# A change to a kernel

A Trainium2 kernel in raw Bass for eight cores. Each change is traced through the code before it is run; then its result is given, and at the end why.

## The inputs

The reference program's inputs, by name, type and shape, before any split over the cores:

~~~text
x: float32 [4, 512, 128]
ctx_768: float32 [4, 77, 96]
mask_BxS2_bk0: bool [4, 77]
mask_BxS2_bf1: bool [4, 77]
L0_attn_A_log: float32 [64]
L0_attn_WB: float32 [64, 128]
L0_attn_WC: float32 [128, 64]
L0_attn_D: float32 [128]
L0_attn_Wg: float32 [64, 128]
L0_attn_bg: float32 [64]
L0_attn_Wout: float32 [128, 128]
L0_attn_bout: float32 [128]
L0_attn_gamma: float32 [128]
L0_attn_beta: float32 [128]
L0_xattn_Wq: float32 [128, 128]
L0_xattn_Wk: float32 [96, 128]
L0_xattn_Wv: float32 [96, 128]
L0_xattn_Wo: float32 [128, 128]
L0_ffn_k0: bool [256, 512]
L0_ffn_k1: bool [512, 512]
L0_ffn_k2: bool [512, 128]
L0_ffn_s0: float32 []
L0_ffn_s1: float32 []
L0_ffn_s2: float32 []
L1_attn_Wk: float32 [128, 128]
L1_attn_bk: float32 [128]
L1_attn_Wv: float32 [128, 128]
L1_attn_bv: float32 [128]
L1_attn_ln_g: float32 [128]
L1_attn_ln_b: float32 [128]
L1_attn_Wo: float32 [128, 128]
L1_attn_bo: float32 [128]
L1_xattn_Wq: float32 [128, 1024]
L1_xattn_Wk: float32 [96, 1024]
L1_xattn_Wv: float32 [96, 1024]
L1_xattn_Wo: float32 [1024, 128]
L1_xattn_bo: float32 [128]
L1_ffn_w_router: float32 [128, 8]
L1_ffn_wi: float32 [8, 128, 512]
L1_ffn_wo: float32 [8, 512, 128]
L2_attn_ln1_w: float32 [128]
L2_attn_ln1_b: float32 [128]
L2_attn_q_w: float32 [128, 128]
L2_attn_q_b: float32 [128]
L2_attn_k_w: float32 [128, 128]
L2_attn_k_b: float32 [128]
L2_attn_v_w: float32 [128, 128]
L2_attn_v_b: float32 [128]
L2_attn_o_w: float32 [128, 128]
L2_attn_o_b: float32 [128]
L2_attn_ln2_w: float32 [128]
L2_attn_ln2_b: float32 [128]
L2_attn_fc_w: float32 [512, 128]
L2_attn_fc_b: float32 [512]
L2_attn_proj_w: float32 [128, 512]
L2_attn_proj_b: float32 [128]
L2_xattn_ln_x_g: float32 [96]
L2_xattn_ln_x_b: float32 [96]
L2_xattn_ln_l_g: float32 [128]
L2_xattn_ln_l_b: float32 [128]
L2_xattn_qn_g: float32 [64]
L2_xattn_kn_g: float32 [64]
L2_xattn_Wq: float32 [128, 128]
L2_xattn_Wkv: float32 [256, 96]
L2_xattn_Wlkv: float32 [256, 128]
L2_xattn_Wo: float32 [128, 128]
L2_xattn_bo: float32 [128]
L2_ffn_W1: float32 [8, 128, 512]
L2_ffn_b1: float32 [8, 512]
L2_ffn_W2: float32 [8, 512, 128]
L2_ffn_b2: float32 [8, 128]
L2_ffn_Wr: float32 [128, 8]
L2_ffn_br: float32 [8]
L3_attn_w_qkv: float32 [384, 128]
L3_attn_w_r1: float32 [128, 128]
L3_attn_b_r1: float32 [128]
L3_attn_w_r2: float32 [1, 128]
L3_attn_b_r2: float32 [1]
L3_attn_w_out: float32 [128, 128]
L3_attn_b_out: float32 [128]
L3_xattn_Wq: float32 [128, 128]
L3_xattn_Wk: float32 [96, 128]
L3_xattn_Wv: float32 [96, 128]
L3_xattn_Wo: float32 [128, 128]
L3_ffn_w_gate: float32 [512, 128]
L3_ffn_w_up: float32 [512, 128]
L3_ffn_w_down: float32 [128, 512]
~~~

## The kernel

This version passes the check below. Parts that the changes do not touch are left out, as marked.

~~~python
from contextlib import ExitStack
import concourse.bass as bass
from concourse import mybir
F32 = mybir.dt.float32
BF16 = mybir.dt.bfloat16
F32R = mybir.dt.float32r
U8 = mybir.dt.uint8
I32 = mybir.dt.int32
ALU = mybir.AluOpType
ACT = mybir.ActivationFunctionType
AX = mybir.AxisListType
CORES = 8
B, T, D = 4, 512, 128
P = 128
SIGNALS = 54
NT = T // P
# ... lines 17 to 23 left out
FC = FF // P
# ... lines 25 to 29 left out
ALL, SERVED = (REF, OWN, REF_MATE, OWN_MATE), (REF, OWN)
# ... lines 31 to 86 left out
        self.L = range(len(X))
        per = 8 // len(X)
        self.ps = [k.psum[:, per * j:per * (j + 1), :] for j in self.L]
class Net:
    def __init__(self, nc, stack, dram):
        self.nc, self.stack, self.dram = nc, stack, dram
        self.w, self.loaded, self.group = {}, {}, {}
        self.layer_no = 0
        for group, columns in WEIGHTS.items():
# ... lines 96 to 110 left out
        self.psum = stack.enter_context(nc.psum_tensor("psum", [P, 8, 512], F32))
# ... lines 112 to 122 left out
        self.ident16 = self.sb("ident_bf16", [P, P], BF16)
# ... lines 124 to 128 left out
        self.unseen = self.sb("unseen_bf16", [P, 4, P], BF16)
# ... lines 130 to 148 left out
    def sb(self, name, shape, dtype=F32):
        return self.stack.enter_context(self.nc.sbuf_tensor(name, shape, dtype))
    def sem(self, name):
        return self.stack.enter_context(self.nc.semaphore(name))
# ... lines 153 to 156 left out
        self.group[group] = tile
# ... lines 158 to 168 left out
        for group in groups:
# ... lines 170 to 174 left out
    def tmp(self, name, shape, dtype=F32):
        return self.layer.enter_context(self.nc.sbuf_tensor(f"{name}_{self.layer_no}", shape, dtype))
LN_SIGNALS = " ln_var ln_rs"
def variances(dve, c, S, src, st, n_rows, tiles, L, eps=None, first=None, twice=False):
# ... lines 179 to 208 left out
def normalise(dve, S, src, out, st, done, L, n_rows=P, tiles=NT, base=0):
    for j in L:
        dve.wait_ge(S["ln_rs"], base + j + 1)
# ... lines 212 to 215 left out
def vector_layernorm(dve, c, S, src, out, st, done, L, n_rows=P, tiles=NT, base=0, eps=None):
    variances(dve, c, S, src, st, n_rows, tiles, L, eps)
    normalise(dve, S, src, out, st, done, L, n_rows, tiles, base)
def pool_layernorm(k, pool, S, st, L, n_rows=P, tiles=NT, base=0):
    for j in L:
# ... lines 221 to 233 stand in the diff
        self.ready_from, self.tile_scale, self.y_at, self.turned = ready_from, tile_scale, y_at, turned
        self.in_sbuf, self.row, self.y_sb = in_sbuf, row, y_sb
        self.width = io.nt * P
        self.Y = ([v[:, 0:self.width].rearrange("p (t n) -> p t n", t=io.nt) for v in yT] if yT is not None else
                  [k.tmp(f"tail_y{j}", [P, io.nt, D])[:, :, :] for j in io.L])
    def add_bias(self, pool):
        for j in self.io.L:
            x = self.io.X[j][:, :, :]
            pool.tensor_tensor(x, x, rep(self.row, 1, self.io.nt), ALU.add).then_inc(self.S["tail_bias"], 1)
    def scalar(self, act):
        S, io = self.S, self.io
        if self.via is not None and not self.in_sbuf:
            for j in io.L:
                act.wait_ge(S[self.ready], self.ready_from + j + 1)
                act.activation(self.yT[j][:, 0:self.width], io.ps[j][:, self.via, 0:self.width], ACT.Identity,
                               bias=self.bias, scale=1.0).then_inc(S["tail_yT_sb"], 1)
        if self.turned:
            for j in io.L:
                act.wait_ge(S["tail_xT"], j + 1)
                if self.following is not None:
                    gain, shift = self.following[1:]
                    act.activation(io.XT[j], io.ps[j][:, self.bank_x, 0:self.width], ACT.Identity, bias=shift, scale=gain)
                else:
                    act.activation(io.XT[j], io.ps[j][:, self.bank_x, 0:self.width], ACT.Copy)
    def tensor(self, pe):
        k, S, io = self.k, self.S, self.io
        if self.via is not None:
            for j in io.L:
                pe.wait_ge(S["tail_yT_sb"], j + 1)
                for t in range(io.nt):
# ... lines 264 to 269 stand in the diff
                for t in range(io.nt):
                    x = io.X[j][:, t, :] if self.following is None else self.following[0][j][:, t, :]
                    ins = pe.transpose(io.ps[j][:, self.bank_x, t * P:(t + 1) * P], x, k.w["ident"])
                ins.then_inc(S["tail_xT"], 1)
    def vector(self, dve, c):
        S, io = self.S, self.io
        def add(j):
            name, each, before = self.y_at
            if self.y_sb is not None:
                dve.wait_ge(S[self.y_sb[j][1]], self.y_sb[j][2])
            else:
                dve.wait_ge(S[name], before + (j + 1) * each)
            if self.row is not None:
                dve.wait_ge(S["tail_bias"], j + 1)
            y = io.ps[j][:, self.bank, 0:self.width] if self.y_sb is None else self.y_sb[j][0]
# ... lines 285 to 307 left out
        for j in io.L:
            dve.wait_ge(S["ln_rs"], self.base + j + 1)
# ... lines 310 to 320 left out
        pool_layernorm(self.k, pool, self.S, self.st, self.io.L, tiles=self.io.nt, base=self.base)
# ... lines 322 to 326 left out
        self.k, self.S, self.st, self.io, self.y, self.xT = k, S, st, io, y, xT
# ... lines 328 to 344 left out
        S, io, st, Y = self.S, self.io, self.st[j], self.out
# ... lines 346 to 370 left out
        pool_layernorm(self.k, pool, self.S, self.st, [j], tiles=self.io.nt)
# ... lines 372 to 413 left out
    S = k.signals("filled above mixed x_in xT")
    io = k.lanes(ALL)
# ... lines 416 to 480 left out
class KeyTables:
    HG = 4
    GROUPS, WIDE, SC, LC = H // HG, HG * DH, HG * CTX, len(ALL) * CTX
    RUNS = -(-SC // P)
# ... lines 485 to 492 left out
        self.k, self.io, self.S, self.wk, self.wv = k, io, S, wk, wv
# ... lines 494 to 506 left out
        k, S = self.k, self.S
# ... lines 508 to 514 left out
    def copy_projected(self, act):
        k, S = self.k, self.S
        act.wait_ge(S["prep_k"], 1)
        act.activation(self.k_all[:, :], k.psum[:, 3, 0:self.LC], ACT.Copy).then_inc(S["prep_k_sb"], 1)
        act.wait_ge(S["prep_v"], 1)
        act.activation(self.V[:, :, :].rearrange("p j n -> p (j n)"), k.psum[0:CTX, 7, :], ACT.Copy).then_inc(S["prep_v_sb"], 1)
    def pick(self, pe):
        k, S = self.k, self.S
# ... lines 523 to 532 left out
    def copy_keys(self, act):
        for g in range(self.GROUPS):
            act.wait_ge(self.S["prep_picked"], g + 1)
            act.activation(self.keys[:, g, :], self.k.psum[:, 2 * g, 0:self.LC], ACT.Copy).then_inc(self.S["prep_keys"], 1)
    def place(self, pe, b):
        k, S = self.k, self.S
# ... lines 539 to 556 left out
        k, S = self.k, self.S
# ... lines 558 to 562 left out
        k, S = self.k, self.S
# ... lines 564 to 572 left out
        k, S, table = self.k, self.S, self.table
# ... lines 574 to 582 left out
        S = self.S
# ... lines 584 to 589 left out
        k, S, low = self.k, self.S, 64
# ... lines 591 to 604 left out
def l0_state_space(k, io, raw):
    nc, w = k.nc, k.w
    L, ps, X, XT = io.L, io.ps, io.X, io.XT
    S = k.signals("pre gate scanned hT_ps hT h_tok hn hnT_ps hnT y step"
                  + LN_SIGNALS + TAIL_SIGNALS + KeyTables.SIGNALS)
    with k.scratch():
        st = [k.tmp(f"stats{j}", [P, NT, 10]) for j in L]
# ... lines 612 to 615 left out
        gate = [k.tmp(f"gate{p}", [P, T]) for p in pairs]
        states = [k.tmp(f"states{p}", [P, T]) for p in pairs]
# ... lines 618 to 624 stand in the diff
            def _(sp):
                sp.wait_ge(k.contexts_loaded, 16 * (4 + 2 * 2 + 1))
            @block.tensor
            def _(pe):
# ... lines 629 to 641 left out
                for j in L:
                    pe.wait_ge(S["hT"], j + 1)
# ... lines 644 to 688 left out
            def _(dve):
# ... lines 690 to 703 left out
                for j in L:
                    dve.wait_ge(S["hT_ps"], j + 1)
                    dve.scalar_tensor_tensor(out=hT[j][:, :], in0=XT[j][:, :], scalar=D1[:, :],
                                             in1=ps[j][:, 0, :], op0=ALU.mult,
                                             op1=ALU.add).then_inc(S["hT"], 1)
# ... lines 709 to 726 left out
def two_sweep_attention(k, io, wq, wo, group):
    nc, w = k.nc, k.w
    L, X, XT, nt = io.L, io.X, io.XT, io.nt
    T = nt * P
# ... lines 731 to 733 left out
    RUNS = -(-SC // P)
# ... lines 735 to 740 left out
    UNITS = nt * GROUPS
# ... lines 742 to 744 left out
    last = len(L) - 1
    WEIGH_AT, TAKE_AT, BY_TOKEN_AT, DIVIDE_AT, TURN_AT, OUT_AT, PROJECT_AT = 2, 2, 3, 4, 5, 6, 7
    STEPS_AT, TURN_X_AT, X_AT = (8, 9, 10, 10, 12), 13, 14
    S = k.signals("kblock_pool q_in q_ps q_high q_low q_parts2 q_parts3 picked warm "
                  "no_parts scores max high nmax_parts turned nmaxT st exp "
                  "pv taken by_token inv attn attn_ps outT step" + LN_SIGNALS + END_SIGNALS)
    prep = k.prep
    table, keys, one_head, kblock, head_of, VA = prep.table, prep.keys, prep.one_head, prep.kblock, prep.head_of, prep.VA
    bank = lambda n: k.psum[:, n, :]
# ... lines 754 to 763 left out
    def ended(s, at):
        j, rest = divmod(s - at, PER)
        return j - 1 if rest == 0 and 1 <= j <= len(L) else None
# ... lines 767 to 769 left out
    with k.scratch():
        st = [k.tmp(f"stats{j}", [P, nt, 10]) for j in L]
# ... lines 772 to 786 left out
        with nc.Block(no_gpsimd_drain=True) as block:
# ... lines 788 to 799 left out
            def _(pe):
# ... lines 801 to 818 left out
                def maxima(j, u, n):
# ... lines 820 to 827 left out
                    if n < 2:
                        pe.wait_ge(S["q_low"], min(n, last) + 1)
# ... lines 830 to 834 left out
                def turn_maxima(j):
# ... lines 836 to 845 left out
                    ins.then_inc(S["turned"], 1)
                def scores_by_key(s):
# ... lines 848 to 854 left out
                    else:
                        pe.wait_ge(S["q_low"], min(2 + s, last) + 1)
# ... lines 857 to 923 left out
            def _(act):
# ... lines 925 to 939 left out
                for s in range(-LEAD, SLOTS + X_AT + 1):
                    j = turning(s, 2)
                    if j is not None:
                        act.wait_ge(S["turned"], j + 1)
# ... lines 944 to 958 left out
                    if j is not None:
# ... lines 960 to 962 left out
                        act.activation(weighed, k.psum[:, 4:6, 0:T], ACT.Copy).then_inc(S["taken"], 1)
# ... lines 964 to 1012 left out
            def _(pool):
# ... lines 1014 to 1027 left out
                for s in range(-LEAD, SLOTS + X_AT + 1):
                    j = turning(s, 0)
                    if j is not None:
                        pool.wait_ge(S["max"], UNITS * (j + 1))
                        if j >= 2:
                            pool.wait_ge(S["turned"], j - 1)
# ... lines 1034 to 1043 left out
def narrow_attention(k, io, wq, wk, wv, wo, group, mask=None):
# ... lines 1045 to 1047 left out
    L, X, XT, nt = io.L, io.X, io.XT, io.nt
    T = nt * P
# ... lines 1050 to 1056 left out
    RUNS = -(-SC // P)
# ... lines 1058 to 1062 left out
    S = k.signals("padded qT_ps qT masked scores max less exp sums inv norm pT_ps pT wv_ps outT y "
                  "yT step" + LN_SIGNALS + END_SIGNALS)
    bank = lambda n: k.psum[:, n, :]
# ... lines 1066 to 1072 left out
    def ended(s, r):
        j, rest = divmod(s - r, PER)
        return j - 1 if rest == 0 and 1 <= j <= len(L) else None
    Y_AT, YT_AT, TURN_Y_AT, STEPS_AT, TURN_X_AT, X_AT = 7, 8, 9, (10, 11, 12, 13, 15), 17, 18
    last = len(L) - 1
    y_bank = lambda j: bank(0 if j == last else 7)
    with k.scratch():
        st = [k.tmp(f"stats{j}", [P, nt, 10]) for j in L]
# ... lines 1081 to 1087 left out
        yT = k.tmp("yT", [P, T])
# ... lines 1089 to 1093 left out
        with nc.Block(no_gpsimd_drain=True) as block:
            @block.tensor
            def _(pe):
# ... lines 1097 to 1132 left out
                def project(j):
                    pe.wait_ge(S["outT"], j + 1)
                    if 1 <= j < last:
# ... lines 1136 to 1138 left out
                for s in range(-6, U + X_AT + 1):
# ... lines 1140 to 1145 left out
                        weigh(g)
                    if ended(s, Y_AT) is not None:
# ... lines 1148 to 1153 stand in the diff
            def _(act):
                for j in L:
                    act.wait_ge(S["qT_ps"], j + 1)
                    act.activation(qT[j][:, :], bank(4 + j)[:, 0:T], ACT.Copy, scale=float(DH) ** -0.5).then_inc(S["qT"], 1)
                for s in range(-3, U + X_AT + 1):
# ... lines 1159 to 1187 left out
                    if j is not None:
# ... lines 1189 to 1191 left out
                        act.activation(yT[:, :], y_bank(j)[:, 0:T], ACT.Copy).then_inc(S["yT"], 1)
# ... lines 1193 to 1244 left out
def l0_signs(k, io):
    nc, w = k.nc, k.w
    L, XT = io.L, io.XT
    PARTS = 2
    BANKS = 6
    S = k.signals("product high low low_x yT step" + LN_SIGNALS + END_SIGNALS)
    bank = lambda n: k.psum[:, n, :]
# ... lines 1252 to 1265 left out
    def ended(s, turns):
        kind, j, _ = item(s - turns)
        return j if kind == "y" else None
    TURN_Y_AT, STEPS_AT, ROOT_AT, X_AT = 1, (2, 3, 3, 4, 5), 4, 12
    def turned(s, later):
        for j in L:
            if s - later == place[("y", j, 0)] + (11 if j + 4 <= len(L) else 7):
                return j
    with k.scratch():
        st = [k.tmp(f"stats{j}", [P, NT, 10]) for j in L]
        parts = {"x": k.tmp("x_parts", [P, 2, PARTS, 1, T], F32R), "h1": k.tmp("h1_parts", [P, 2, PARTS, FC, T], F32R),
                 "h2": k.tmp("h2_parts", [P, 2, PARTS, FC, T], F32R)}
        yT = k.tmp("yT", [P, T])[:, :]
# ... lines 1279 to 1285 left out
        with nc.Block(no_gpsimd_drain=True) as block:
            @block.tensor
            def _(pe):
                k.have(pe, "const")
                def product(s):
# ... lines 1291 to 1304 left out
                    for c in range(chunks):
                        wait_for_parts(pe, before, j, c)
                        for a in range(PARTS):
# ... lines 1308 to 1317 stand in the diff
            def _(act):
                k.have(act, "vec")
                for s in range(N + X_AT + 1):
# ... lines 1321 to 1329 left out
                    if kind == "y":
# ... lines 1331 to 1333 left out
                        act.activation(yT, y_bank(j), ACT.Copy, scale=k.scale_size[:, 1:2]).then_inc(S["yT"], 1)
                    if turned(s, 1) is not None:
# ... lines 1336 to 1360 left out
    for group in AFTER_L0:
# ... lines 1362 to 1384 left out
class Fold:
    FIRST = (0, 5, 10, H)
    RUNS = -(-H * CTX // P)
# ... lines 1388 to 1403 left out
        self.vo_from = self.qk_from + H
# ... lines 1405 to 1440 left out
def l1_quaternion(k, io, fold):
    nc, w = k.nc, k.w
    L, ps, X, XT = io.L, io.ps, io.X, io.XT
    NQ = NT * D // 4
    S = k.signals("biases conjugated retrieved_dve kv_ps key_in val_in sq norm2 root normed folding folded zeros spaced bound memory n n_ps nT y "
                  "step pool_step" + LN_SIGNALS + TAIL_SIGNALS)
    last = len(L) - 1
    with k.scratch():
        st = [k.tmp(f"stats{j}", [P, NT, 10]) for j in L]
# ... lines 1450 to 1458 left out
        nT = [v[:, :, :].rearrange("p c n -> p (c n)") for v in sq]
# ... lines 1460 to 1466 stand in the diff
            return ap.rearrange("p t (c q) -> p t c q", c=4)
# ... lines 1468 to 1470 left out
        LATE = fold.GROUPS
        fold_bank = lambda n: ps[n % len(L)][:, 1, :]
        with nc.Block(no_gpsimd_drain=True) as block:
            @block.tensor
            def _(pe):
# ... lines 1476 to 1482 left out
                def folds(a, b):
                    for n in range(a, b):
# ... lines 1485 to 1487 left out
                        else:
# ... lines 1489 to 1494 stand in the diff
                    b = bound[j][:, :, :].rearrange("p c (t q) -> p c t q", t=NT)
# ... lines 1496 to 1503 left out
                folds(fold.vo_from, fold.vo_from + fold.GROUPS)
                memory_of(2)
# ... lines 1506 to 1511 stand in the diff
                        for t in range(NT):
# ... lines 1513 to 1523 left out
                folds(fold.chunks - LATE, fold.chunks)
                pe.wait_ge(S["folded"], fold.chunks)
                tail.tensor(pe)
            @block.scalar
            def _(act):
# ... lines 1529 to 1536 left out
                act.activation(fold.spaced_ctx, k.ctxT_all[:, :, :], ACT.Copy).then_inc(S["spaced"], 1)
                def keep(a, b):
                    for n in range(a, b):
                        act.wait_ge(S["folding"], n + 1)
                        fold.keep(act, n, fold_bank(n)).then_inc(S["folded"], 1)
# ... lines 1542 to 1610 left out
            def _(pool):
                c = Chain(pool, S["pool_step"])
                pool.memset(fold.spaced, 0.0).then_inc(S["zeros"], 1)
                k.have(pool, "rows")
                for a, row in enumerate((w["bk1"], w["bv1"])):
                    pool.tensor_copy(biases[:, a, :].rearrange("p (c q) -> p c q", c=4),
                                     row.rearrange("p (q c) -> p c q", c=4)).then_inc(S["biases"], 1)
# ... lines 1618 to 1621 left out
def wide_attention(k, io, fold):
    nc, w = k.nc, k.w
    L, X, XT, nt = io.L, io.X, io.XT, io.nt
    QK, VO, RUNS, FIRST, RUN, GROUPS = fold.QK, fold.VO, fold.RUNS, fold.FIRST, fold.RUN, fold.GROUPS
# ... lines 1626 to 1632 left out
    S = k.signals("padded scores max less exp sums inv norm pT_ps pT "
                  "used y yT step" + LN_SIGNALS + END_SIGNALS)
    bank = lambda n: k.psum[:, n, :]
# ... lines 1636 to 1641 left out
        before = u - PER
        return before + 1 if unit(u)[1] == GROUPS - 1 else before + nt + 1
    def ended(s, at):
        j, rest = divmod(s - at, PER)
        return j - 1 if rest == 0 and 1 <= j <= len(L) else None
# ... lines 1647 to 1650 left out
    with k.scratch():
        st = [k.tmp(f"stats{j}", [P, nt, 10]) for j in L]
# ... lines 1653 to 1657 left out
        yT = k.tmp("yT", [P, T])[:, :]
# ... lines 1659 to 1663 left out
        with nc.Block(no_gpsimd_drain=True) as block:
# ... lines 1665 to 1669 left out
            def _(pe):
# ... lines 1671 to 1690 left out
                def share(g, b):
                    j, hg = divmod(g, GROUPS)
                    i = RUN[hg] + b
                    last = RUNS - 1
# ... lines 1695 to 1699 left out
                    pe.matmul(bank(6 + j % 2), VO[j][0:rows, i * P:(i + 1) * P], pT[0:rows, g % 2, b, :],
                              start=(i == 0), stop=(i == last)).then_inc(S["y" if i == last else "used"], 1)
                pe.wait_ge(S["padded"], 1)
                for s in range(-6, U + 20):
# ... lines 1704 to 1708 left out
                    if 0 <= g < len(L) * GROUPS and b < runs_of[g % GROUPS]:
# ... lines 1710 to 1715 stand in the diff
            def _(act):
                act.activation(early[:, :], w["headmask"], ACT.Exp)
                k.have(act, "vec")
                for s in range(-3, U + 20):
# ... lines 1720 to 1745 left out
                    if j is not None:
# ... lines 1747 to 1749 left out
                        act.activation(yT, bank(6 + j % 2), ACT.Identity, bias=w["xbo1"],
                                       scale=1.0).then_inc(S["yT"], 1)
# ... lines 1752 to 1802 left out
def l1_mixture(k, io, served):
    nc, w = k.nc, k.w
    ps, X, XT, L = io.ps, io.X, io.XT, served.L
# ... lines 1806 to 1809 left out
    S = k.signals("logits less exp masks cum disp taken xin h_ps h eo_ps eo gates gd gd2 ct_ps ct y_tile step"
                  + LN_SIGNALS + TAIL_SIGNALS + TWICE_SIGNALS)
    bank = lambda n: k.psum[:, n, :]
    with k.scratch():
        st = [k.tmp(f"stats{j}", [P, NT, 12]) for j in L]
# ... lines 1815 to 1826 left out
        eo = room[0:CAP, 0:NL * E * D].rearrange("p (l e n) -> p l e n", l=NL, e=E)
# ... lines 1828 to 1834 stand in the diff
        with nc.Block(no_gpsimd_drain=True) as block:
            @block.tensor
            def _(pe):
                k.have(pe, "L1", "L1wi", "L1wo", "const")
                for j in io.L:
                    for t in range(NT):
                        at = (NT * j + t) * E
# ... lines 1842 to 1853 stand in the diff
                    for half in range(2):
# ... lines 1855 to 1888 left out
                for i in range(NB):
# ... lines 1890 to 1899 left out
                    ins.then_inc(S["y_tile"], 1)
                tail.tensor(pe)
            @block.scalar
            def _(act):
# ... lines 1904 to 1918 left out
                for e in range(E):
                    act.wait_ge(S["h_ps"], e + 1)
                    act.activation(hid[:, e, :, :].rearrange("p (a c) n -> p a (c n)", a=2),
                                   k.psum[:, 4 * (e % 2):4 * (e % 2) + 2, 0:2 * NL * CAP], ACT.Relu).then_inc(S["h"], 1)
                for i in range(NB):
                    act.wait_ge(S["ct_ps"], i + 1)
                    if i >= 2:
                        act.wait_ge(S["y_tile"], i - 1)
                    act.activation(ct[:, i % 2, :].rearrange("p (a n) -> p a n", a=2),
                                   k.psum[0:CAP, 4 * (i % 2):4 * (i % 2) + 2, :], ACT.Copy).then_inc(S["ct"], 1)
# ... lines 1929 to 2008 left out
class ExpertRows:
    def __init__(self, k, S):
        self.k, self.S = k, S
# ... lines 2012 to 2020 left out
    def scalar(self, act):
        k, S, w = self.k, self.S, self.k.w
# ... lines 2023 to 2034 left out
        act.activation(self.b1[:, :], k.psum[0:E * FC, 0, 0:P], ACT.Copy).then_inc(S["b1_turned"], 1)
        act.wait_ge(S["rest_ps"], 1)
        act.wait_ge(S["b2_sum"], 1)
        act.activation(self.rest[:, :], k.psum[:, 6, 0:E], ACT.Identity, bias=self.b2[:, :], scale=1.0).then_inc(S["rest"], 1)
        act.wait_ge(S["rows_ps"], 1)
        act.activation(self.rows[:, :].rearrange("p (b n) -> p b n", n=4 * P), k.psum[0:3, 4:6, :], ACT.Copy).then_inc(S["rows"], 1)
    def tensor(self, pe):
        k, S, w = self.k, self.S, self.k.w
        W2 = k.group["L2w2"]
        pe.transpose(k.psum[0:E * FC, 0, 0:P], w["b1"], w["ident"]).then_inc(S["b1_ps"], 1)
# ... lines 2045 to 2062 left out
        S, out, left = self.S, self.parts[:, :, :], self.left[:, :]
# ... lines 2064 to 2071 left out
def l2_linear_attention(k, io):
    nc, w = k.nc, k.w
    L, ps, X, XT = io.L, io.ps, io.X, io.XT
    VW = DH + 1
    SHARE = {"pool": (0, 7), "dve": (7, H)}
    S = k.signals("qkv_ps z expz qk vones q_in relu_b1 b2_sum others others_b1 b1_ps b1_turned rows_ps rows rest_ps rest rest_high rest_left rest_mid rest_parts kv_in kv_prod inner inner_pool attn a_ps aT x_ob o_tok x1 n2 n2_ps n2T fc_ps h "
                  "y step" + LN_SIGNALS + TAIL_SIGNALS + TWICE_SIGNALS + LastContext.SIGNALS)
    following = LastContext(k, S)
    with k.scratch():
        hT = [k.group["L1wi"][:, j * FC * T:(j + 1) * FC * T].rearrange("p (c n) -> p c n", c=FC) for j in L]
        st = [k.tmp(f"stats{j}", [P, NT, 12]) for j in L]
        xn = [k.tmp(f"xn{j}", [P, NT, D]) for j in L]
        xnT = [k.tmp(f"xnT{j}", [P, T]) for j in L]
        z = [k.tmp(f"z{j}", [P, NT, 2 * D]) for j in L]
        ez = [k.tmp(f"ez{j}", [P, NT, 2 * D]) for j in L]
        rz = [hT[j][:, 2:4, :].rearrange("p c n -> p (c n)").rearrange("p (t n) -> p t n", t=NT) for j in L]
# ... lines 2088 to 2091 left out
        o = [k.tmp(f"o{j}", [P, H, VW]) for j in L]
        rs = [k.psum[:, 1, j * H:(j + 1) * H] for j in L]
# ... lines 2094 to 2100 stand in the diff
            t, j = i // 2, i % 2
            a, b = SHARE[share]
# ... lines 2103 to 2107 left out
        following.scratch()
        with nc.Block(no_gpsimd_drain=True) as block:
            @block.sync
            def _(sp):
                for group in ("L2w1", "L2w2"):
                    sp.dma_start(k.group[group][:, :], k.dram[group]).then_inc(k.loaded[group], 16)
                table.sync(sp)
                sp.wait_ge(k.b1_written, 16)
# ... lines 2116 to 2121 stand in the diff
                                        start=True, stop=True)
                    ins.then_inc(S["qkv_ps"], 1)
                pe.wait_ge(S["qk"], 2)
# ... lines 2125 to 2130 stand in the diff
                        ins = pe.transpose(ps[j][:, 0, t * P:(t + 1) * P], attn[j][:, t, :], w["ident"])
                    ins.then_inc(S["a_ps"], 1)
                for j in L:
                    pe.wait_ge(S["aT"], j + 1)
                    for t in range(NT):
# ... lines 2136 to 2141 stand in the diff
                        ins = pe.transpose(ps[j][:, 0, t * P:(t + 1) * P], xn[j][:, t, :], w["ident"])
                    ins.then_inc(S["n2_ps"], 1)
                for f in range(FC):
                    for j in L:
# ... lines 2146 to 2148 left out
                        pe.matmul(ps[j][:, f % 2, :], w["fc"][:, f * P:(f + 1) * P], xnT[j][:, :],
                                  start=True, stop=True).then_inc(S["fc_ps"], 1)
                for j in L:
                    pe.wait_ge(S["h"], 2 * (FC - 1) + j + 1)
                    for t in range(NT):
                        for f in range(FC):
                            ins = pe.matmul(ps[j][:, 2, t * P:(t + 1) * P], hT[j][:, f, t * P:(t + 1) * P],
                                            w["proj"][:, f * P:(f + 1) * P], start=(f == 0), stop=(f == FC - 1))
                    ins.then_inc(S["y"], 1)
                tail.tensor(pe)
            @block.scalar
            def _(act):
# ... lines 2161 to 2171 left out
                for j in L:
                    act.wait_ge(S["a_ps"], j + 1)
                    act.activation(xnT[j][:, :], ps[j][:, 0, :], ACT.Copy).then_inc(S["aT"], 1)
# ... lines 2175 to 2270 left out
class LastContext:
# ... lines 2272 to 2274 left out
    RUNS = -(-HG * CTX // P)
    SIGNALS = " last_zeros last_mover last_kT last_values last_placed_ps last_placed"
    def __init__(self, k, S):
        self.k, self.S = k, S
# ... lines 2279 to 2283 left out
        self.before = self.HG * CTX - CTX
# ... lines 2285 to 2289 left out
    def scalar_keys(self, act):
        k, S = self.k, self.S
# ... lines 2292 to 2294 left out
        act.activation(self.V[:, :], k.psum[0:CTX, 2, P:2 * P], ACT.Copy).then_inc(S["last_values"], 1)
        for h in range(H):
            act.activation(self.kblock[:, h, :], k.psum[:, 2, 0:CTX], ACT.Copy, scale=k.w["headmask"][:, h:h + 1])
    def scalar_values(self, act):
        act.wait_ge(self.S["last_placed_ps"], 1)
        act.activation(self.VA[:, :, :, :, :].rearrange("p b g j n -> p (b g j n)"),
                       self.k.psum[:, 5, 0:self.RUNS * P], ACT.Copy).then_inc(self.S["last_placed"], 1)
    def tensor_keys(self, pe):
        k, S, w = self.k, self.S, self.k.w
        context = k.ctxT[OWN]
        k.have(pe, "ctxw")
        pe.matmul(k.psum[:, 2, 0:CTX], w["xk3"], context, start=True, stop=True).then_inc(S["last_kT"], 1)
        pe.matmul(k.psum[0:CTX, 2, P:2 * P], context, w["xv3"], start=True, stop=True).then_inc(S["last_kT"], 1)
    def tensor_values(self, pe):
        k, S = self.k, self.S
# ... lines 2310 to 2318 left out
class SortedRows:
    TOKENS = 2 * T
    TILES = (TOKENS + E * (P - 1)) // P
    ROW = D + 4
# ... lines 2323 to 2327 left out
def l2_perceiver(k, io):
    nc, w = k.nc, k.w
    L, ps, X, XT = io.L, io.ps, io.X, io.XT
    KEYS = T + CTX
    UNITS = 2 * NT * 2
    S = k.signals("zeros cn cn_ps cnT ckv_ps ckv qkv_ps v sq rms root inv_c c_rms qk ck q_ps q_sb k_sb scl mask scores max "
                  "exp pT_ps pT pTc pv attn a_ps aT y blank step" + LN_SIGNALS + TAIL_SIGNALS)
    with k.scratch():
        st = [k.tmp(f"stats{j}", [P, NT, 10]) for j in L]
# ... lines 2337 to 2339 left out
        xn = [k.tmp(f"xn{j}", [P, NT, D]) for j in L]
        xnT = [k.tmp(f"xnT{j}", [P, T]) for j in L]
# ... lines 2342 to 2355 left out
        nmax = [k.tmp(f"nmax{j}", [P, 2]) for j in L]
        rs = [k.tmp(f"rs{j}", [P, 2]) for j in L]
# ... lines 2358 to 2364 stand in the diff
        def unit(n):
# ... lines 2366 to 2371 left out
        with nc.Block(no_gpsimd_drain=True) as block:
# ... lines 2373 to 2376 left out
                sp.dma_start(sorted_zero.dram.rearrange("(t p) n -> p t n", p=P), sorted_zero.rows).then_inc(k.zeros_written, 16)
# ... lines 2378 to 2383 stand in the diff
                        pe.matmul(ps[j][:, t // 2, (t % 2) * 2 * D:(t % 2 + 1) * 2 * D], x, w["xqkv2"][:, 0:2 * D],
# ... lines 2385 to 2576 left out
            def _(pool):
# ... lines 2578 to 2586 left out
                pool.iota(sorted_zero.ids, [[P, SortedRows.TILES]], base=SortedRows.TOKENS, channel_multiplier=1).then_inc(S["blank"], 1)
                tail.gpsimd(pool)
def l2_switch(k, io, ternary):
    nc, w = k.nc, k.w
    L, ps, X, XT = io.L, io.ps, io.X, io.XT
    NB = len(L) * NT
    TILES, ROW = SortedRows.TILES, SortedRows.ROW
# ... lines 2594 to 2598 left out
    S = k.signals("k128 absum total mean logits less exp onehot count slots map iota x_high x_low onto "
                  "x0 x1 x2 x3 x_rows ids xT_ps xT h_ps h hT_ps hT y_ps y_in y_sb fetched0 fetched1 fetched2 x_ps "
                  "half slots_x slots_ps step" + LN_SIGNALS)
    S["placed"] = k.sem("switch_placed")
    S["scattered"] = k.sem("switch_scattered")
    UNITS = ((1, 0, NT // 2), (1, NT // 2, NT), (0, 0, NT))
    bank = lambda n: k.psum[:, n, :]
# ... lines 2606 to 2610 left out
    with k.scratch():
        st = k.tmp("stats", [P, RING, 10])
# ... lines 2613 to 2630 left out
        with nc.Block(no_gpsimd_drain=True) as block:
            @block.sync
            def _(sp):
# ... lines 2634 to 2637 left out
                sp.wait_ge(S["scattered"], 16 * TILES)
# ... lines 2639 to 2643 left out
            def _(pe):
                k.have(pe, "L2", "L2w1", "L2w2", "const")
                for j in L:
                    for t in range(NT):
# ... lines 2648 to 2653 stand in the diff
                    pe.matmul(bank(2)[:, 0:E], k.ones16[:, :], onehot[:, b, :], start=(b == 0), stop=(b == NB - 1))
                for b in range(NB - 1):
                    pe.matmul(bank(1)[:, (b + 1) * E:NB * E].rearrange("p (b e) -> p b e", e=E), k.ones16[:, :],
# ... lines 2657 to 2662 stand in the diff
                    skip_runtime_bounds_check_because="a count of at most 8 expert ends, clamped to 7 by VectorE")
                pe.wait_ge(S["x_high"], 2)
# ... lines 2665 to 2689 left out
                def turn_h(n):
                    pe.wait_ge(S["h"], n + 1)
                    if n >= 2:
                        pe.wait_ge(S["hT"], n - 1)
# ... lines 2694 to 2696 left out
                def down(n):
                    e = chosen[n]
                    pe.wait_ge(S["hT"], n + 1)
# ... lines 2700 to 2702 left out
                    for f in range(FC):
                        pe.matmul(out, hT[:, n % 2, f * P:(f + 1) * P], W2[:, bass.ds(e * FF + f * D, D)],
# ... lines 2705 to 2709 left out
                for n in range(TILES + 2):
                    if n % GROUP == 2 and 2 <= n // GROUP + 1 < LOADS:
                        turn_x(n // GROUP + 1)
                    if n < TILES:
# ... lines 2714 to 2717 left out
                    if 0 <= n - 1 < TILES:
                        turn_h(n - 1)
                    if 0 <= n - 2:
# ... lines 2721 to 2726 stand in the diff
                        ins = pe.transpose(bank(u)[:, t * P:(t + 1) * P], X[j][:, t, :], w["ident"])
                    ins.then_inc(S["x_ps"], 1)
# ... lines 2729 to 2733 left out
            def _(act):
# ... lines 2735 to 2740 left out
                def copy_x(g):
                    many = len(in_load(g)) * P
# ... lines 2743 to 2746 left out
                for n in range(1, TILES + 1):
# ... lines 2748 to 2752 left out
                    act.activation(hT[:, (n - 1) % 2, :], bank(2 + (n - 1) % 2), ACT.Relu).then_inc(S["hT"], 1)
# ... lines 2754 to 2759 left out
            def _(dve):
# ... lines 2761 to 2805 left out
                for n in range(TILES + 4):
# ... lines 2807 to 2812 left out
                    if n % 2 == 0 and n >= 4:
                        dve.wait_ge(S["ln_rs"], pair_of(n - 4) + 1)
                        for m in (n - 5, n - 4):
                            if m >= 0:
                                dve.tensor_scalar(ys[:, m, :], y[:, ring(m), :], st[:, ring(m), 6:7], st[:, ring(m), 9:10],
                                                  ALU.subtract, ALU.mult).then_inc(S["y_sb"], 1)
# ... lines 2819 to 2857 left out
            def _(pool):
# ... lines 2859 to 2862 left out
                pool.iota(x_rows[:, :, D].bitcast(I32), [[P, NB]], base=0, channel_multiplier=1).then_inc(S["ids"], 1)
# ... lines 2864 to 2872 left out
                def scatter(n):
                    if n % GROUP == 0:
                        pool.wait_ge(S[f"x{n // GROUP}"], 16)
                    pool.wait_ge(S["y_sb"], n + 1)
# ... lines 2877 to 2886 left out
def l3_attention(k, io):
    nc, w = k.nc, k.w
    ps, L = io.ps, io.L
    XTR, XTO = k.XT[REF], k.XT[OWN]
    XTS = k.XTslots[:, :, :].rearrange("p s n -> p (s n)")
    SN = 2
# ... lines 2893 to 2896 left out
    KEY_TILES = [range(SLOT_TILES[1][0] + 1), range(SLOT_TILES[0][1] + 1)]
    TILES = [(s, b) for s in range(SN) for b in KEY_TILES[s]]
    UNSEEN = {(0, 0): 0, (0, 1): 1, (1, 2): 2, (1, 3): 3}
    UNITS = [(g, s, b) for g in range(GROUPS) for s, b in TILES]
# ... lines 2901 to 2904 left out
    S = k.signals("q_ps k_ps zeros pick v_ps v_ones v blk blk_ps blk_k r1 h1 r2 keep rows kf kr km ksplit qf qk qh qr qm"
                  " qsplit picked in_act in_dve s1 part_max nmax nmax_parts nmax_ps nmaxT s2 exp pv outT o_ps attn"
                  " a_ps aT y step astep" + LN_SIGNALS + TAIL_SIGNALS)
# ... lines 2908 to 2922 left out
    with k.scratch():
        st = [k.tmp(f"stats{s}", [P, 1, 10]) for s in range(SN)]
# ... lines 2925 to 2944 left out
        yT = [k.tmp(f"yT{s}", [P, P]) for s in range(SN)]
        tail = Tail(k, S, st, io, via=1, ready="y", bias=w["b_out"], yT=yT)
# ... lines 2947 to 3250 left out
def l3_bitnet(k, io, ternary):
    nc, w = k.nc, k.w
    L, ps, X, XT, NT, T = io.L, io.ps, io.X, io.XT, io.nt, io.nt * P
    S = k.signals("unround quant x_ps xqT gu_ps silu hid hscale hq hq_ps hqT y_tile step"
                  + LN_SIGNALS + TAIL_SIGNALS)
    UNITS = 2 * NT
    with k.scratch():
        st = [k.tmp(f"stats{j}", [P, NT, 10]) for j in L]
# ... lines 3259 to 3270 left out
        tail = Tail(k, S, st, io, turned=False, y_at=("y_tile", 1, UNITS - 2), tile_scale=sd)
        with nc.Block(no_gpsimd_drain=True) as block:
            @block.tensor
            def _(pe):
# ... lines 3275 to 3297 left out
                def down(n):
# ... lines 3299 to 3303 left out
                    ins.then_inc(S["y_tile"], 1)
# ... lines 3305 to 3313 left out
            def _(act):
# ... lines 3315 to 3321 left out
                for n in range(UNITS + 1):
# ... lines 3323 to 3327 left out
                    if n >= 1:
                        j, t = (n - 1) % 2, (n - 1) // 2
                        act.wait_ge(S["hq_ps"], n)
                        if n - 1 >= 2:
                            act.wait_ge(S["y_tile"], n - 2)
# ... lines 3333 to 3382 left out
def build(nc, dram):
    with ExitStack() as stack:
        k = Net(nc, stack, dram)
        w = k.w
        four, served, slots = k.lanes(ALL), k.lanes(SERVED), k.slots()
# ... lines 3388 to 3393 left out
        with ExitStack() as across:
            fold = Fold(k, across, len(ALL))
# ... lines 3396 to 3407 left out
def layout(i):
# ... lines 3409 to 3464 left out
    row, col = np.arange(P)[:, None], np.arange(P)[None, :]
# ... lines 3466 to 3498 left out
    for core in range(CORES):
# ... lines 3500 to 3523 left out
    for core in range(CORES):
# ... lines 3525 to 3528 left out
~~~

## The check

Each version is built for the chip and then run in the instruction-level simulator with its race detector on. The run must end, and the outputs must be finite and agree with the reference within bounds. A version can fail by a data race, a semaphore race, a deadlock, NaN or inf, wrong values, a read of memory that it has not written, or a refusal by the build. The simulator fills memory that was never written with NaN and refuses most reads of bytes that still belong to an earlier tile. The race detector takes semaphore waits and drains, with what follows from them, as order. Queue order serves between TensorE's matmuls and transposes, except in the row-tile case below; on another engine it does not order a compute instruction's write after an earlier compute instruction's read, whatever the distance. It also counts as data races, when nothing orders them, two engines on one PSUM bank and 32-partition quadrant, reads included; two matmuls from different row tiles of one tiling mode into one bank and quadrant; and two Pool instructions in which different Q7 cores both read or both write the same 16 partitions, the cores being counted from each operand's start partition. A wait on an engine's compute instruction covers its earlier compute instructions. Most reads of SBUF or PSUM bytes last written under another tensor's name are refused, padding included.

## Change 1, to the kernel above

~~~diff
--- before.py
+++ after.py
@@ -221,13 +221,17 @@
         pool.wait_ge(S["ln_var"], base + j + 1)
         pool.tensor_tensor(st[j][0:n_rows, 0:tiles, 9], st[j][0:n_rows, 0:tiles, 8],
                            k.half[0:n_rows, 0:tiles], ALU.pow).then_inc(S["ln_rs"], 1)
+def idle_products(k, pe, bank, many):
+    for _ in range(many):
+        pe.matmul(k.psum[:, bank, :], k.ident16[:, :], k.unseen[:, :, :].rearrange("p a n -> p (a n)"), start=True, stop=True)
 TWICE_SIGNALS = " tail_var2 tail_rs2 tail_xn tail_xn_ps"
 TAIL_SIGNALS = " tail_bias tail_yT_sb tail_y tail_x tail_xT"
 class Tail:
     def __init__(self, k, S, st, io, base=0, via=None, ready=None, bias=None, bank=3, yT=None,
                  bank_x=2, x_factor=1.0, y_scale=None, y_at=("tail_y", 1, 0), tile_scale=None, ready_from=0,
-                 turned=True, in_sbuf=False, row=None, y_sb=None, following=None):
+                 turned=True, in_sbuf=False, row=None, y_sb=None, idle=None, following=None):
         self.following = following
+        self.idle = idle
         self.k, self.S, self.st, self.io, self.base, self.via = k, S, st, io, base, via
         self.ready, self.bias, self.bank, self.yT = ready, bias, bank, yT
         self.bank_x, self.x_factor, self.y_scale = bank_x, x_factor, y_scale
@@ -264,6 +268,8 @@
                     ins = pe.transpose(io.ps[j][:, self.bank, t * P:(t + 1) * P],
                                        self.yT[j][:, t * P:(t + 1) * P], k.w["ident"])
                 ins.then_inc(S["tail_y"], 1)
+        if self.idle is not None:
+            idle_products(k, pe, self.idle, 16)
         if self.turned:
             for j in io.L:
                 pe.wait_ge(S["tail_x" if self.following is None else "tail_xn"], j + 1)
@@ -618,7 +624,7 @@
         hT = [k.tmp(f"hT{j}", [P, T]) for j in L]
         hn = [k.tmp(f"hn{j}", [P, NT, D]) for j in L]
         hnT = [k.tmp(f"hnT{j}", [P, T]) for j in L]
-        tail = Tail(k, S, st, io, base=len(L), bank=1, bank_x=0, y_at=("y", 1, 0), row=w["bout_row"])
+        tail = Tail(k, S, st, io, base=len(L), bank=1, bank_x=0, y_at=("y", 1, 0), row=w["bout_row"], idle=6)
         prep = KeyTables(k, io, S, w["k0"], w["v0"])
         with nc.Block(no_gpsimd_drain=True) as block:
             @block.sync
@@ -1148,6 +1154,8 @@
                         project(ended(s, Y_AT))
                     if ended(s, TURN_Y_AT) is not None:
                         end.turn_y(pe, ended(s, TURN_Y_AT), yT[:, :], "yT")
+                    if ended(s, TURN_X_AT) == last:
+                        idle_products(k, pe, 3, 12)
                     if ended(s, TURN_X_AT) is not None:
                         end.turn_x(pe, ended(s, TURN_X_AT))
             @block.scalar
@@ -1308,10 +1316,13 @@
                             ins = pe.matmul(out, weights[:, c, f * P:(f + 1) * P], parts[before][:, j % 2, a, c, :],
                                             start=(c == 0 and a == 0), stop=(c == chunks - 1 and a == PARTS - 1))
                     ins.then_inc(S["product"], 1)
+                idle_products(k, pe, 5, 9)
                 for s in range(N + X_AT + 1):
                     product(s)
                     if ended(s, TURN_Y_AT) is not None:
                         end.turn_y(pe, ended(s, TURN_Y_AT), yT, "yT")
+                    if turned(s, 0) == L[-1]:
+                        idle_products(k, pe, 0, 12)
                     if turned(s, 0) is not None:
                         end.turn_x(pe, turned(s, 0))
             @block.scalar
@@ -1460,7 +1471,7 @@
         normed = [v[:, :, :].rearrange("p c n -> p (c n)") for v in key]
         yT = [v[:, :, :].rearrange("p c n -> p (c n)") for v in val]
         half_bias = w["bo1_row"]
-        tail = Tail(k, S, st, io, base=len(L), bank=0, bank_x=1, y_at=("y", 1, 0), row=half_bias, yT=yT, x_factor=2.0)
+        tail = Tail(k, S, st, io, base=len(L), bank=0, bank_x=1, y_at=("y", 1, 0), row=half_bias, yT=yT, x_factor=2.0, idle=7)
         def tiles(ap):
             return ap.rearrange("p c (t q) -> p t c q", t=NT)
         def in_order(ap):
@@ -1489,6 +1500,8 @@
                             pe.wait_ge(S["folded"], n - len(L) + 1)
                         fold.product(pe, n, fold_bank(n)).then_inc(S["folding"], 1)
                 folds(0, fold.vo_from)
+                pe.wait_ge(S["folded"], fold.vo_from)
+                idle_products(k, pe, 7, 36)
                 def memory_of(j):
                     pe.wait_ge(S["bound"], j + 1)
                     pe.matmul(ps[j][:, 0, :], w["tri"], bound[j][:, :, :].rearrange("p c n -> p (c n)"), start=True, stop=False)
@@ -1506,6 +1519,7 @@
                 memory_of(3)
                 folds(fold.vo_from + fold.GROUPS, fold.chunks - LATE)
                 pe.wait_ge(S["folded"], fold.chunks - LATE)
+                idle_products(k, pe, 7, 16)
                 for i in range(len(L) + 1):
                     if i < len(L):
                         pe.wait_ge(S["n"], i + 1)
@@ -1710,6 +1724,8 @@
                         share(g, b)
                     if ended(s, 6) is not None:
                         end.turn_y(pe, ended(s, 6), yT, "yT")
+                    if ended(s, 14) == len(L) - 1:
+                        idle_products(k, pe, 0, 14)
                     if ended(s, 14) is not None:
                         end.turn_x(pe, ended(s, 14))
             @block.scalar
@@ -1828,7 +1844,7 @@
         ct = room[0:CAP, NL * E * D:NL * E * D + 2 * E * P].rearrange("p (a n) -> p a n", a=2)
         xn = [k.tmp(f"xn{j}", [P, NT, D]) for j in L]
         k.by_place = k.group["L1"][:, 3 * T:3 * T + 6 * D].rearrange("p (a n) -> p a n", a=2)
-        tail = Tail(k, S, st, served, following=(xn, w["ln1_w"], w["ln1_b"]), y_at=("y_tile", NT, 0), yT=[k.group["L2w2"][:, j * T:(j + 1) * T] for j in L])
+        tail = Tail(k, S, st, served, following=(xn, w["ln1_w"], w["ln1_b"]), idle=6, y_at=("y_tile", NT, 0), yT=[k.group["L2w2"][:, j * T:(j + 1) * T] for j in L])
         wi = w["wi"].rearrange("p (e f) -> p e f", e=E)
         wo = w["wo"].rearrange("p (e c n) -> p e c n", e=E, c=FC)
         late = [w["late_ref"], w["late_own"]]
@@ -1842,12 +1858,14 @@
                         ins = pe.matmul(bank(2)[:, at:at + E], XT[j][:, t * P:(t + 1) * P], w["router1"],
                                         start=True, stop=True)
                 ins.then_inc(S["logits"], 1)
+                idle_products(k, pe, 0, 18)
                 pe.wait_ge(S["masks"], 1)
                 flat = mask16[:, :, :, :].rearrange("p a b e -> p (a b e)")
                 pe.matmul(bank(6)[:, 0:2 * NBR * E], k.ones16[:, :], flat, start=True, stop=True)
                 served16 = mask16[:, :, 0:NB, :].rearrange("p a b e -> p a (b e)")
                 pe.matmul(bank(6)[:, 2 * NBR * E:2 * NBR * E + 2 * NB * E].rearrange("p (a n) -> p a n", a=2),
                           k.tri16[:, :], served16, start=True, stop=True).then_inc(S["cum"], 1)
+                idle_products(k, pe, 1, 16)
                 for i in range(NB):
                     j, t = i // NT, i % NT
                     pe.wait_ge(S["disp"], i + 1)
@@ -2094,7 +2112,7 @@
         queries = [ps[j][:, 3, :].rearrange("p (t n) -> p t n", t=NT) for j in L]
         attn = [k.tmp(f"attn{j}", [P, NT, D]) for j in L]
         z2 = [z[j][:, :, 0:D] for j in L]
-        tail = Tail(k, S, st, io, base=2, following=(z2, w["ln_l_g"], w["ln_l_b"]), bank=2, y_at=("y", 1, 0), row=w["proj_b_row"], yT=xnT)
+        tail = Tail(k, S, st, io, base=2, following=(z2, w["ln_l_g"], w["ln_l_b"]), bank=2, y_at=("y", 1, 0), row=w["proj_b_row"], yT=xnT, idle=5)
         weights, biases = k.by_place[:, 0, :], k.by_place[:, 1, :]
         x_ob = [hT[j][:, 0, :].rearrange("p (t n) -> p t n", t=NT) for j in L]
         def queries_by_sums(eng, i, share):
@@ -2116,6 +2134,7 @@
             @block.tensor
             def _(pe):
                 k.have(pe, "L2", "const")
+                idle_products(k, pe, 7, 18)
                 for j in L:
                     for t in range(NT):
                         ins = pe.matmul(ps[j][:, t, 0:3 * D], XT[j][:, t * P:(t + 1) * P], weights[:, :],
@@ -2125,6 +2144,7 @@
                 following.tensor_keys(pe)
                 table.tensor(pe)
                 following.tensor_values(pe)
+                idle_products(k, pe, 6, 24)
                 for j in L:
                     pe.wait_ge(S["attn"], (NT - 1) * 2 + j + 1)
                     for t in range(NT):
@@ -2136,6 +2156,7 @@
                         ins = pe.matmul(ps[j][:, 2, t * P:(t + 1) * P], xnT[j][:, t * P:(t + 1) * P], w["o2"],
                                         start=True, stop=True)
                     ins.then_inc(S["o_tok"], 1)
+                idle_products(k, pe, 7, 16)
                 for j in L:
                     pe.wait_ge(S["n2"], j + 1)
                     for t in range(NT):
@@ -2358,7 +2379,7 @@
         pT = [k.group["L1"][:, T + j * T:T + (j + 1) * T] for j in L]
         sorted_zero = SortedRows(k)
         pTc = [k.tmp(f"pTc{j}", [CTX, P]) for j in L]
-        tail = Tail(k, S, st, io, base=2, bank=1, y_at=("y", 1, 0), row=w["xbo2_row"], yT=xnT)
+        tail = Tail(k, S, st, io, base=2, bank=1, y_at=("y", 1, 0), row=w["xbo2_row"], yT=xnT, idle=6)
         TURN, WEIGH, DIVIDE = 2, 3, 4
         def both(j):
             return ps[j][:, 0:2, :].rearrange("p b (t n) -> p (b t) n", t=2)
@@ -2378,6 +2399,7 @@
             @block.tensor
             def _(pe):
                 k.have(pe, "L2", "ctxw", "const")
+                idle_products(k, pe, 7, 18)
                 def project(j):
                     for t in range(NT):
                         x = XT[j][:, t * P:(t + 1) * P]
@@ -2648,6 +2670,7 @@
                         ins = pe.matmul(ps[j][:, 0, t * E:(t + 1) * E], XT[j][:, t * P:(t + 1) * P],
                                         w["router2"], start=True, stop=True)
                     ins.then_inc(S["logits"], 1)
+                idle_products(k, pe, 3, 10)
                 pe.wait_ge(S["onehot"], 1)
                 pe.matmul(bank(1)[:, 0:E], k.tri16[:, :], onehot[:, 0, :], start=True, stop=True)
                 for b in range(NB):
@@ -2657,6 +2680,7 @@
                               rep(onehot[:, b, :], 1, NB - 1 - b), start=(b == 0), stop=False)
                 pe.matmul(bank(1)[:, E:NB * E], k.tri16[:, :], onehot[:, 1:NB, :].rearrange("p b e -> p (b e)"),
                           start=False, stop=True).then_inc(S["count"], 1)
+                idle_products(k, pe, 3, 8)
                 pe.wait_ge(S["map"], 1)
                 _, chosen = nc.values_load_multi_w_load_instructions(
                     expert_of[0:1, :], engines=[mybir.EngineType.PE], min_val=0, max_val=E - 1,
@@ -2721,6 +2745,8 @@
                         down(n - 2)
                     if n == GROUP - 1:
                         turn_x(1)
+                pe.wait_ge(S["hT"], TILES)
+                idle_products(k, pe, 3, 36)
                 for u, (j, a, b) in enumerate(UNITS):
                     pe.wait_ge(S[f"fetched{u}"], 16)
                     for t in range(a, b):
~~~

### Trace

1. Hunks in order.
 - `idle_products` is added: `many` matmuls into `k.psum[:, bank, :]`, with `k.ident16` stationary and `k.unseen` as the moving operand. `Tail` gains `idle`.
 - `Tail.tensor` calls 16 idle products after the y part and before the `tail_x`/`tail_xn` waits.
 - l0_state_space: tail idle on bank 6.
 - narrow_attention: bank 3, 12 products before the last `turn_x`.
 - l0_signs: bank 5 (9) at the start; bank 0 (12) before the last `turn_x`.
 - l1_quaternion: tail idle 7; a new wait on `folded` at `fold.vo_from`, then bank 7 (36); bank 7 (16) after the existing wait.
 - wide_attention: bank 0 (14) before the last `turn_x`.
 - l1_mixture: tail idle 6; bank 0 (18); bank 1 (16).
 - l2_linear_attention: tail idle 5; bank 7 (18), bank 6 (24), bank 7 (16).
 - l2_perceiver: tail idle 6; bank 7 (18).
 - l2_switch: bank 3 (10), bank 3 (8); a new wait `hT >= TILES`, then bank 3 (36).

2. Legality. `ident16` is [128,128] BF16. `unseen` is [128,4,128] BF16, viewed as [128,512]. The output is [128,512] F32, which is 2048 bytes and exactly one bank. The Trainium skill's page on PSUM allows one bank per matmul and fp32 output. No shape or dtype fault.

3. What does each product disturb? `start=True` clears the written bits and overwrites the whole bank in all four quadrants. Three things must therefore hold: no live value in that bank, no group left open there, and no ScalarE or VectorE access to it in flight. MATMULs complete in program order, so TensorE-to-TensorE overwrites are ordered, except in the row-tile case. No increment is attached, so no semaphore count moves.

4. Are `ident16` and `unseen` written before the first read? `self.ident16` and `self.unseen` are allocated in `Net`. The lines that fill them are left out. l0_signs, l1_mixture, l2_linear_attention, l2_perceiver and l2_switch call `k.have(pe, ..."const")` before their idle products. The earliest use is the tail of l0_state_space, after that layer's y products. No printed line shows them unwritten there.

5. l0_state_space, four lanes: `per` = 2, so ps[j] is banks 2j and 2j+1. The tail has `bank=1` (banks 1, 3, 5, 7 hold y) and `bank_x=0`. Bank 6 is ps[3][0].
 - VectorE's tail add reads bank 7 for lane 3, not 6.
 - An earlier reader of bank 6 is the `scalar_tensor_tensor` with `in1=ps[j][:, 0, :]`. PE waits `S["hT"], j + 1` for all four lanes, which closes it.
 - Does KeyTables still read bank 6 through `copy_keys` (`2 * g`)? Its projections use banks 3 and 7, which y later occupies. The exact order lies in lines left out.
 - After the idle products, lane 3's own transpose overwrites bank 6. No conflict is seen.

6. narrow_attention. At s with `ended(s, 17) == last`, `turn_y` (9 steps after the lane's end) has already been issued. y of the last lane is in bank 0 (`y_bank`); queries were in bank 4 + j. By then `yT` of the last lane has come out of the weigh, project chain, so the score and probability work is behind it. Which bank takes the turned y and the turned x is set in `end` arguments left out. Nothing printed puts a reader on bank 3.

7. l0_signs. The bank 5 products precede `product(0)`, so this block has put nothing there yet. At the end, `turned(s, 0) == 3` holds at place(y,3)+7. `turn_y` for lane 3 was issued at +1, behind `yT` of lane 3, so the high/low readers of that lane's chain have finished. `BANKS = 6` suggests products cycle through banks 0 to 5. The map for `y_bank` and the `end` banks is left out, so bank 0 is neither confirmed nor refuted; no printed line reads it at that point.

8. l1_quaternion. `fold_bank(n)` is ps[n % 4][1], i.e. banks 1, 3, 5, 7. Product n in the steady state waits `folded >= n - 3`.
 - Last trip of `folds(0, vo_from)`: n = vo_from−1 waits for vo_from−4, so up to four keeps may be outstanding, one of them in bank 7. The new `pe.wait_ge(S["folded"], fold.vo_from)` covers all of them before bank 7 is overwritten.
 - Can that wait deadlock? `keep` waits `folding >= n+1`, and vo_from increments are attached to products already issued. ScalarE's schedule of `keep` calls between other waits (1542-1610) is left out. The printed facts show no cycle.
 - Second place: `folded >= chunks - LATE` stands immediately before. Memory products go to ps[j][0], which is banks 0, 2, 4, 6. Closed.
 - Tail: `folded >= fold.chunks` precedes, y is in the even banks (`bank=0`), idle is in 7. Closed for fold readers; an nT reader of bank 7 would have to precede the y product that uses nT.

9. wide_attention. y accumulates in banks 6 + j%2. At s = U+14, every `share` is done and `turn_y` of lane 3, at U+6, waits on its yT. That follows the scores, max, exp, pT chain. Bank 0 has no printed reader left; the `end` banks are left out.

10. l1_mixture. Logits are in bank 2, cum in bank 6. The 18 products use bank 0 and the 16 use bank 1, before any `disp` work. VectorE can read banks 2 and 6 meanwhile, which differ. Tail on `served`: two lanes, `per` = 4, y in banks 3 and 7, x in 2 and 6. Idle bank 6 is lane 1's x bank, before its transpose. The cum reader is behind `disp`. ct is read from banks 0, 1, 4, 5. No conflict found.

11. l2_linear_attention. The opening 18 on bank 7 are followed by qkv, whose lane 1 t=3 product overwrites it in order. Then bank 6, right after `table.tensor` and `following.tensor_values`. ScalarE reads `k.psum[:, 6, 0:E]` for `rest`: can it still be reading?
 - It precedes the `rows` copy on ScalarE. The signals run rest_ps, rest, rest_high..., rest_parts, rows_ps.
 - The rows product would need the parts made from `rest`, and `rows` occupies banks 4 and 5, while `last_placed` is read from bank 5. A PE wait on `rest_parts` or `rows` would cover the read.
 - Lines 2045-2062 and 2310-2318 are left out, so this is the tightest place. The names support order; nothing printed contradicts it.
 - qkv in bank 6 (lane 1, t=2) is behind `qk >= 2`. `queries` live in banks 3 and 7, untouched by 6.

12. Same layer, bank 7 after the o2 products: does this destroy `queries[1]`? PE waited `attn >= (NT-1)*2 + j + 1`, i.e. 7 and 8 of 8, so every tile's attention has ended. o_tok is in banks 2 and 6. Closed. Tail bank 5 = ps[1][1]: fc output f odd is read for `h`; PE waits `h >= 2(FC-1)+2`, all of them. y and x use banks 2 and 6. Closed.

13. l2_perceiver. The opening bank 7 comes before this block's products. Tail: y in banks 1 and 5, x in 2 and 6; idle 6 is overwritten by lane 1's transpose later. Attention readers lie before `aT`, hence before y. Closed as far as printed.

14. l2_switch. Logits are in banks 0 and 4, counts in 1 and 2, idle in 3. The count group's accumulation in bank 1 is not touched. Final: ScalarE reads `bank(2 + (n-1) % 2)` and increments `hT`; the wait at TILES covers the last read of bank 3. `down(TILES-1)` already waited for that value, so the wait cannot hang. The next transposes use banks 0, 1, 2.

15. Weighing. Each traceable bank is free, and every tail choice avoids the y bank that VectorE is reading. The riskiest access is bank 6 in l2_linear_attention, held by the rest-to-rows chain; the `end` banks and the filling of `unseen` come next. If one of these failed, it would be a PSUM race first, or an unwritten read. The forecast is a pass.

Verdict before the run: it passes the check (chance of passing: 75 in 100).

### Result

The version passed the check. It also gave the right result on a Trainium2 chip.

## Why change 1 passed

A near version failed with a data race:

~~~text
PsumBankConflict: PSUM bank conflict (core 0): PE WRITE(psum) and the earlier DVE READ(psum) both use PSUM bank 7, partitions 0-31, and nothing orders them: the earlier instruction is DVE instruction #943 and engine PE is only synchronized with DVE instructions through #931.
Prior Instruction I-5684 : DVE TensorTensor wait:S[step0_20]>=6 out=[dt.float32@inner1_8_set+504:[[1152, 128], [1, 648]]] in=[dt.float32@psum_set+3896:[[4096, 128], [8, 9], [0, 9], [1, 8]], dt.float32@kv1_8_set:[[72, 128], [0, 9], [1, 72]]] op=AluOpType.mult  update:S[step0_22]++1
[cut]
~~~

From that version to this one:

~~~diff
--- before.py
+++ after.py
@@ -2145,5 +2145,5 @@
                 table.tensor(pe)
                 following.tensor_values(pe)
-                idle_products(k, pe, 7, 24)
+                idle_products(k, pe, 6, 24)
                 for j in L:
                     pe.wait_ge(S["attn"], (NT - 1) * 2 + j + 1)
~~~

The place is `idle_products(k, pe, 6, 24)` in `l2_linear_attention`, issued before PE waits on `S["attn"]`.

The queries are read straight from PSUM: `queries = [ps[j][:, 3, :] ...]`, which with two lanes of four banks is banks 3 and 7. The near version differs in one number, bank 7, and its run names the pair. VectorE's TensorTensor reads `psum_set+3896`. Bank 7 starts at element 3584, so the read starts 312 elements in, which is tile 2 (256) plus head 7 times 8 (56). That is lane 1, VectorE's share `(7, H)`. PE was ordered only through DVE #931, while the reader is #943.

The rule comes from the message and the Trainium skill's page on PSUM: two engines on one bank and quadrant need an order, reads included. Each idle product covers the whole bank, and its result is not used.

Bank 6 holds no queries. Its earlier users in the printed lines of this layer are lane 1's tile-2 `qkv` product and ScalarE's copy of `k.psum[:, 6, 0:E]` for `rest`. PE waits `pe.wait_ge(S["qk"], 2)`, but the lines that order the `rest` copy before the idle products are left out. The passing run reported no race there.

Where bank 7 is used later in the layer, the `attn` waits at 7 and 8 of 8 come first.

The trace in hindsight. Step 11 decided it, with "`queries` live in banks 3 and 7, untouched by 6", and step 12 gave the later bank 7 use its own reason.

One detail in step 11 is false as a reading of the printed list: "The signals run rest_ps, rest, rest_high..., rest_parts, rows_ps". The printed list has `rows_ps rows` ahead of `rest_ps`. What supports the order is ScalarE's code, which waits `rest_ps` and then `rows_ps`; the PE wait stays unprinted.

Steps 4 to 9, 11 and 13 rest in part on left-out lines, among them the filling of `unseen`, the `end` banks, the `keep` schedule and the `rest` chain. For the simulator's check, the passing run settles these doubts: no race, deadlock or unwritten read was reported there.

To carry over. When filler matmuls are added ahead of a wait, list every tensor that other engines read or write straight in PSUM at that point, and choose a bank that holds no live value and no open group and whose earlier readers and writers TensorE has already waited for, since even an unused result conflicts by bank and quadrant.
